# A change to a kernel

A Trainium2 kernel in raw Bass. Each change is traced through the code before it is run; then its result is given, and at the end why.

## The inputs

The reference program's inputs, by name, type and shape:

~~~text
x: float32 [8, 64, 64, 192]
L0_conv_w_q: float32 [192, 24]
L0_conv_w_k: float32 [192, 24]
L0_conv_w_v: float32 [192, 24]
L0_conv_w_o: float32 [24, 192]
L0_conv_gamma: float32 []
L1_conv_norm_w: float32 [192]
L1_conv_norm_b: float32 [192]
L1_conv_sel_w1: float32 [16, 4]
L1_conv_sel_b1: float32 [16]
L1_conv_sel_w2: float32 [4, 16]
L1_conv_sel_b2: float32 [4]
L1_conv_fc1_w: float32 [384, 192]
L1_conv_fc1_b: float32 [384]
L1_conv_conv_w: float32 [384, 1, 3]
L1_conv_conv_b: float32 [384]
L1_conv_fc2_w: float32 [192, 384]
L1_conv_fc2_b: float32 [192]
~~~

## The kernel

This version passes the check below. Parts that the changes do not touch are left out, as marked.

~~~python
import concourse.bass as bass
from concourse import mybir
from contextlib import ExitStack
F32 = mybir.dt.float32
F32R = mybir.dt.float32r
I32 = mybir.dt.int32
ALU = mybir.AluOpType
ACT = mybir.ActivationFunctionType
AX = mybir.AxisListType
P = 128
B, HH, WW, C = 8, 64, 64, 192
L = HH * WW
HC = C // 2
D = C // 8
DIN = 2 * C
M1 = DIN // P
CH = 512
NCH = L // CH
TC = CH // P
NT = L // P
G = 32
WARM = 4
RW = CH // WW
NQ = NT // WARM
PS_SLOTS = 8
LN_EPS = 1e-5
OW = C + 1
QT = 4
AHEAD = 5 * QT
PAIRS = NT * QT
N_STEPS = 15
N_SETUP = 7 + M1 + 2 + 2 + 1
N_DIR = 17
def conv_seq_two_layers(nc, x, wqkv, wo, gamma, nwb, nwc, nbc, nb0, sw1, sb1, sw2, sb2,
                        fc1, fc1b, cw, cb, fc2, fc2b, consts, out):
    ctx = ExitStack()
    with ctx:
        def sb(name, shape, dt=F32):
            return ctx.enter_context(nc.sbuf_tensor(name, shape, dt))
        def sem(name):
            return ctx.enter_context(nc.semaphore(name))
# ... lines 42 to 45 left out
        WQKV = sb("WQKV", [HC, 2, 3 * G])
        WO = sb("WO", [P, OW])
        gam = sb("gam", [P, 1])
        NWB = sb("NWB", [P, C])
        NWC = sb("NWC", [HC, 2])
        NBC = sb("NBC", [HC, 2])
# ... lines 52 to 54 left out
        CW = sb("CW", [P, M1, 3])
        CB = sb("CB", [P, M1])
# ... lines 57 to 62 left out
        RANK = sb("RANK", [1, 4])
        nbm = sb("nbm", [P, 1])
        XL = sb("XL", [P, 2, TC, C])
        XTC = sb("XTC", [HC, 2, 2, CH])
        QA = sb("QA", [P, L], F32R)
        KA = sb("KA", [P, L], F32R)
        VT = sb("VT", [G, 2, CH])
        V = sb("V", [P, NT, G])
        QC = sb("QC", [P, 5 * P], F32R)
        MP = sb("MP", [P, 5, QT])
        NM = sb("NM", [P, TC])
        PE_ = sb("PE_", [P, PS_SLOTS, CH])
        PVS = sb("PVS", [P, CH])
        XR = sb("XR", [P, TC, C])
        RS = sb("RS", [P, 2])
        X1 = sb("X1", [P, NT, C])
        ST = sb("ST", [P, TC, 6])
        CST = sb("CST", [P, 5, TC])
        TMP = sb("TMP", [P, 6, TC])
        nmr = sb("nmr", [P, TC])
        rstd = sb("rstd", [P, TC])
        XN = sb("XN", [P, TC, C])
        GW = sb("GW", [P, TC, C])
        GS = sb("GS", [P, NT])
        GG = sb("GG", [P, NT])
        DV = sb("DV", [P, NT])
        SA = sb("SA", [P, 2])
        XNT = sb("XNT", [HC, 2, L])
        HB = sb("HB", [P, 2, M1, CH + 2])
        T = sb("T", [P, 2, M1, CH])
        SC = sb("SC", [1, 4])
        HID = sb("HID", [1, 16])
        LG = sb("LG", [1, 4, 16])
        LO = sb("LO", [1, 4])
        MX = sb("MX", [1, 1])
        EQ = sb("EQ", [1, 4])
        DF = sb("DF", [1, 1])
        DI = sb("DI", [1, 1], I32)
        PS = ctx.enter_context(nc.psum_tensor("PS", [P, 8, CH], F32))
# ... lines 102 to 111 left out
        high_done = sem("high_done")
        low_done = sem("low_done")
        vt_done = sem("vt_done")
        v_ready = sem("v_ready")
        vzero = sem("vzero")
        parts_copied = [sem(f"parts_copied{i}") for i in range(NCH // 2)]
        q5_loaded = sem("q5_loaded")
        qt_loaded = [sem(f"qt_loaded{k}") for k in range(4)]
        s1_done = sem("s1_done")
        max_done = sem("max_done")
        nm_ready = sem("nm_ready")
        m4_moved = sem("m4_moved")
        mrow_done = sem("mrow_done")
        qm_ready = sem("qm_ready")
        s2_done = sem("s2_done")
        exp_done = sem("exp_done")
        pv_done = sem("pv_done")
        pvs_ready = sem("pvs_ready")
        xr_loaded = sem("xr_loaded")
        o_done = sem("o_done")
        rs_ready = sem("rs_ready")
        x1_ready = sem("x1_ready")
        bn_done = sem("bn_done")
        pool_step = sem("pool_step")
# ... lines 136 to 141 left out
        xnt_a = sem("xnt_a")
# ... lines 143 to 165 left out
            (CB[:, :], cb), (W2[:, :, :], fc2), (B2[:, :], fc2b), (SW1[:, :, :], sw1), (SB1[:, :], sb1),
            (SW2[:, :, :], sw2), (SB2[:, :], sb2), (RANK[:, :], consts[3, 0:1, 0:4]),
        ]
        NW = len(loads)
        def score_bank(j, t):
            return (4, 5, 0, 1)[t % 4] if isinstance(j, int) and j == NCH - 1 else 4 + t % 2
        def carry(engine):
            engine.sem_inc(carried, 1)
        @block.sync
        def _(sp):
            for dst, src in loads:
                sp.dma_start(dst, src).then_inc(wload, 16)
            def chunk_of(tensor, b, c):
                return tensor[bass.ds(b, 1), :, bass.ds(c * TC, TC), :].rearrange("a p i c -> (a p) i c")
            def load_x(n, c):
                sp.wait_ge(xt_done, n * NCH + (c + 1))
                carry(sp)
                sp.dma_start(XL[:, c % 2], chunk_of(x_t, n, c)).then_inc(xl_loaded[c % 2], 16)
            def copy_parts(n, i):
                sp.wait_ge(low_done, n * NCH + (2 * i + 4))
                carry(sp)
                cols = slice(i * 2 * CH, (i + 1) * 2 * CH)
                for dst, g, s in ((QA, 1, 0), (QA, 3, 2), (KA, 2, 0), (KA, 3, 1)):
                    sp.dma_start(dst[g * G:(g + 1) * G, cols].bitcast(F32),
                                 dst[s * G:(s + 1) * G, cols].bitcast(F32)).then_inc(parts_copied[i], 16)
            def first_tiles(n):
                sp.wait_ge(parts_copied[0], n * 64 + 64)
                sp.dma_start(QC[:, :].bitcast(F32), QA[:, 0:5 * P].bitcast(F32)).then_inc(q5_loaded, 16)
            def prepare(n):
                for c in range(2, NCH):
                    load_x(n, c)
                    if c % 2 == 0 and c >= 4:
                        copy_parts(n, c // 2 - 2)
                    if c == 5:
                        first_tiles(n)
                for i in (NCH // 2 - 2, NCH // 2 - 1):
                    copy_parts(n, i)
            def load_query(tile, k, tiles=1):
                sp.dma_start(QC[:, k * P:(k + tiles) * P].bitcast(F32),
                             QA[:, bass.ds(tile * P, tiles * P)].bitcast(F32)).then_inc(qt_loaded[k], 16)
            def first_window(b):
                sp.wait_ge(s1_done, b * PAIRS + AHEAD)
                for t in range(5, 9):
                    load_query(t, t % 4)
            def residual(b, j):
                sp.wait_ge(x1_ready, b * (2 * NCH) + j * 2 + 2)
                sp.dma_start(XR[:, :, :], chunk_of(x_t, b, j)).then_inc(xr_loaded, 16)
            def attend(b, j, tiles):
                for k in range(tiles):
                    sp.wait_ge(s1_done, b * PAIRS + j * (4 * QT) + (AHEAD + (k + 1) * QT))
                    load_query(j * 4 + (9 + k), (k + 1) % 4)
                    if k == 1:
                        residual(b, j)
                if tiles < 2:
                    residual(b, j)
            def attention(b):
                with sp.Fori(0, NCH - 3) as j:
                    attend(b, j, 4)
                attend(b, NCH - 3, 3)
                attend(b, NCH - 2, 0)
                attend(b, NCH - 1, 0)
            def store(b, c):
                sp.wait_ge(out_ready, b * NCH + c + 2)
                sp.dma_start(chunk_of(out_t, b, c), X1[:, bass.ds(c * TC, TC), :]).then_inc(stored, 16)
            load_x(0, 0)
            load_x(0, 1)
            prepare(0)
            first_window(0)
            with sp.Fori(0, B - 1) as b:
                attention(b)
                load_x(b + 1, 0)
# ... lines 237 to 244 left out
            with sp.Fori(0, NCH) as c:
                store(B - 1, c)
            sp.wait_ge(stored, 16 * NCH * B + 16)
        @block.gpsimd
        def _(pool):
# ... lines 250 to 256 left out
            def statistics(b, c):
                n = b * (NCH * N_STEPS) + c * N_STEPS
                step = [0]
                def op(*parts):
                    for out, x, y, how in parts:
                        step[0] += 1
                        pool.tensor_tensor(out, x, y, how).then_inc(pool_step, 1)
                    pool.wait_ge(pool_step, n + step[0])
                pool.wait_ge(bn_done, b * (2 * NCH) + c * 2 + 2)
                pool.wait_ge(xn_ready, b * NT + c * TC + 1)
                msum, mdiff, vsum, a, y, w = (TMP[:, k, :] for k in range(6))
                op((mdiff, ST[:, :, 1], ST[:, :, 4], ALU.subtract), (vsum, ST[:, :, 2], ST[:, :, 5], ALU.add))
# ... lines 269 to 278 left out
            def weigh(b, c):
                pool.wait_ge(xn_ready, b * NT + c * TC + (TC + 1))
                pool.wait_ge(gs_ready, b * NCH + c + 1)
                pool.tensor_tensor(GW[:, :, :], XN[:, :, :], NWB[:, :].unsqueeze(1).broadcast_to([P, TC, C]),
                                   ALU.mult).then_inc(gw_ready, 1)
                xv = X1[:, bass.ds(c * TC, TC), :]
                pool.tensor_tensor(xv, xv, B2[:, :].unsqueeze(1).broadcast_to([P, TC, C]), ALU.add).then_inc(x1b_ready, 1)
            def attention(b):
                with pool.Fori(0, NCH - 1) as c:
                    statistics(b, c)
                    weigh(b, c)
# ... lines 290 to 297 left out
        def _(act):
# ... lines 299 to 303 left out
            def copy_xt(n, c):
                act.wait_ge(xt_done, n * NCH + (c + 3))
                act.wait_ge(proj_done, n * NCH + (c + 1))
                nc.scalar.activation(XTC[:, c % 2, 0, :], PS[0:HC, 2 * (c % 2), :], ACT.Copy).then_inc(xtc_a, 1)
            def high_parts(n, c):
                act.wait_ge(proj_done, n * NCH + (c + 3))
                cols = slice(c * CH, (c + 1) * CH)
                nc.scalar.activation(VT[:, c % 2, :], PS[2 * G:3 * G, 4 + c % 2, :], ACT.Copy)
                nc.scalar.activation(QA[0:G, cols], PS[0:G, 4 + c % 2, :], ACT.Copy)
                nc.scalar.activation(KA[G:2 * G, cols], PS[G:2 * G, 4 + c % 2, :], ACT.Copy).then_inc(high_done, 1)
            def copy_sums(b, j):
                act.wait_ge(pv_done, b * (NCH * NQ) + j * NQ + (NQ + 2))
                act.wait_ge(o_done, b * (2 * NCH) + j * 2 + 2)
                nc.scalar.activation(PVS[:, :], PS[:, 6, :], ACT.Copy).then_inc(pvs_ready, 1)
            def copy_xnt(b, c, k):
                act.wait_ge(xnt_done, b * (2 * NCH) + c * 2 + (k + 3))
                nc.scalar.activation(XNT[:, k, bass.ds(c * CH, CH)], PS[0:HC, 7, :], ACT.Copy).then_inc(xnt_a, 1)
            def normalise(b, j, t):
                if t == 0:
                    act.wait_ge(rstd_ready, b * NCH + j + 2)
                    act.wait_ge(xnt_done, b * (2 * NCH) + j * 2 + 2)
                    act.wait_ge(gw_ready, b * NCH + j + 1)
                nc.scalar.activation(XN[:, t, :], X1[:, bass.ds(j * TC + t, 1), :].rearrange("p a c -> p (a c)"),
                                     ACT.Identity, bias=nmr[:, t:t + 1], scale=rstd[:, t:t + 1]).then_inc(xn_ready, 1)
            def turn(b, n):
                if b is not None:
                    copy_sums(b, NCH - 1)
                if n is not None:
                    copy_xt(n, 0)
                for c in range(NCH):
                    if n is not None:
                        if c < NCH - 1:
                            copy_xt(n, c + 1)
                        high_parts(n, c)
                    if b is not None:
                        if c == 3:
                            for t in range(TC):
                                normalise(b, NCH - 1, t)
                        if c in (4, 5):
                            copy_xnt(b, NCH - 1, c - 4)
            def maximum_row(b, j):
                act.wait_ge(mrow_done, b * NCH + j + 1)
                nc.scalar.activation(QA[0:1, bass.ds(j * CH, CH)], PS[0:1, 7, :], ACT.Copy).then_inc(qm_ready, 1)
            def attend(b, j, with_max, with_out):
                for t in range(NT):
                    if t % WARM == 0:
                        act.wait_ge(pv_done, b * (NCH * NQ) + j * NQ + (t // WARM + 1))
                    act.wait_ge(s2_done, b * (NCH * NT) + j * NT + (t + 1))
                    nc.scalar.activation(PE_[:, t % PS_SLOTS, :], PS[:, score_bank(j, t), :], ACT.Exp).then_inc(exp_done, 1)
                    if with_out:
                        if t == 3:
                            copy_sums(b, j - 1)
                        if t in range(17, 17 + TC):
                            normalise(b, j - 1, t - 17)
                        if t in (22, 26):
                            copy_xnt(b, j - 1, 0 if t == 22 else 1)
                    if with_max and t == 30:
                        maximum_row(b, j + 1)
            def attention(b):
                maximum_row(b, 0)
                attend(b, 0, True, False)
                with act.Fori(1, NCH - 1) as j:
                    attend(b, j, True, True)
                attend(b, NCH - 1, False, True)
            def hidden_chunk(b, c, s):
                act.wait_ge(conv_done, b * NCH + c + 1)
                for m in range(M1):
                    act.wait_ge(fc1_done, b * (NCH * M1) + c * M1 + (m + 1))
                    nc.scalar.activation(HB[:, s, m, 1:CH + 1], PS[:, 3 + m, :], ACT.Identity,
                                         bias=FB1[:, m:m + 1]).then_inc(h_ready, 1)
            def middle_tap(b, c, s):
                act.wait_ge(fc2_done, b * (2 * NCH) + c * 2 + 2)
                act.wait_ge(h_ready, b * (NCH * M1) + c * M1 + 2 * M1)
                for m in range(M1):
                    ins = nc.scalar.activation(T[:, s, m, :], HB[:, s, m, 1:CH + 1], ACT.Identity,
                                               bias=CB[:, m:m + 1], scale=CW[:, m, 1:2])
                ins.then_inc(mid_ready, 1)
            def gelu(b, c, s):
                act.wait_ge(conv_done, b * NCH + c + 3)
                nc.scalar.activation(T[:, s], T[:, s], ACT.Gelu).then_inc(gelu_done, 1)
            def feed_forward(b):
                hidden_chunk(b, 0, 0)
                middle_tap(b, 0, 0)
                hidden_chunk(b, 1, 1)
                with act.Fori(0, NCH // 2 - 1) as i:
                    for u in range(2):
                        gelu(b, i * 2 + u, u)
                        middle_tap(b, i * 2 + (u + 1), 1 - u)
                        hidden_chunk(b, i * 2 + (u + 2), u)
                gelu(b, NCH - 2, 0)
                middle_tap(b, NCH - 1, 1)
                gelu(b, NCH - 1, 1)
# ... lines 396 to 404 left out
        def _(dve):
            dve.wait_ge(wload, 16 * NW)
            nc.vector.tensor_scalar(WO[:, 0:C], WO[:, 0:C], gam[:, 0:1], None, ALU.mult).then_inc(setup, 1)
            nc.vector.tensor_reduce(nbm[:, :], NB0[:, :], AX.X, ALU.add).then_inc(wprep, 1)
            dve.wait_ge(wprep, 1)
            nc.vector.tensor_scalar(nbm[:, :], nbm[:, :], 1.0 / C, None, ALU.mult).then_inc(setup, 1)
            dve.wait_ge(wb1, 1)
            for k in range(2):
                nc.vector.tensor_scalar(W1[:, k, :], W1[:, k, :], NWC[:, k:k + 1], None, ALU.mult).then_inc(setup, 1)
            dve.sem_inc(setup, 1)
            dve.wait_ge(setup, N_SETUP)
            def copy_xt(n, c):
                dve.wait_ge(xt_done, n * NCH + (c + 3))
                dve.wait_ge(proj_done, n * NCH + (c + 1))
                nc.vector.tensor_copy(XTC[:, c % 2, 1, :], PS[0:HC, 2 * (c % 2) + 1, :]).then_inc(xtc_v, 1)
            def low_parts(n, c):
                cols = slice(c * CH, (c + 1) * CH)
                dve.wait_ge(high_done, n * NCH + (c + 1))
                nc.vector.tensor_tensor(QA[2 * G:3 * G, cols], PS[0:G, 4 + c % 2, :], QA[0:G, cols].bitcast(F32),
                                        ALU.subtract)
                nc.vector.scalar_tensor_tensor(KA[0:G, cols], PS[G:2 * G, 4 + c % 2, :], ident[G:2 * G, G:G + 1],
                                               KA[G:2 * G, cols].bitcast(F32), ALU.add, ALU.subtract).then_inc(low_done, 1)
            def copy_v(n, c):
                dve.wait_ge(vt_done, n * NCH + (c + 1))
                nc.vector.tensor_copy(V[:, c * TC:(c + 1) * TC, 0:D],
                                      PS[:, 6, 0:TC * G].rearrange("p (t e) -> p t e", e=G)[:, :, 0:D]).then_inc(v_ready, 1)
            def take_max(b, unit, tile, quarter, bank):
                dve.wait_ge(s1_done, b * PAIRS + unit + 1)
                if isinstance(quarter, int):
                    where = MP[:, tile, quarter:quarter + 1]
                else:
                    where = MP[:, tile, bass.ds(quarter, 1)]
                nc.vector.tensor_reduce(where, PS[:, bank:bank + 2, :], AX.XY, ALU.max).then_inc(max_done, 1)
            def join_max(b, j, units):
                dve.wait_ge(max_done, b * PAIRS + units + 2)
                nc.vector.tensor_reduce(NM[:, :], MP[:, 0:TC, :], AX.X, ALU.max, negate=True).then_inc(nm_ready, 1)
            def add_layer0(b, j, h):
                n = b * (2 * NCH) + j * 2
                if h == 0:
                    dve.wait_ge(xr_loaded, b * (16 * NCH) + j * 16 + 16)
                    dve.wait_ge(stored, b * (16 * NCH) + 16)
                dve.wait_ge(o_done, n + (h + 3))
                ov = PS[:, 7, 0:2 * OW].rearrange("p (t c) -> p t c", c=OW)
                nc.vector.reciprocal(RS[:, :], ov[:, :, C]).then_inc(rs_ready, 1)
                dve.wait_ge(rs_ready, n + (h + 1))
                for t in range(2):
                    ins = nc.vector.scalar_tensor_tensor(
                        X1[:, bass.ds(j * TC + (2 * h + t), 1), :].rearrange("p a c -> p (a c)"),
                        ov[:, t, 0:C], RS[:, t:t + 1], XR[:, 2 * h + t, :], ALU.mult, ALU.add)
                ins.then_inc(x1_ready, 1)
            def token_statistics(b, j, h):
                if h == 0:
                    dve.wait_ge(rstd_ready, b * NCH + j + 1)
                dve.wait_ge(x1_ready, b * (2 * NCH) + j * 2 + (h + 3))
                carry(dve)
                for t in range(2):
                    ins = nc.vector.bn_stats(ST[:, 2 * h + t, :],
                                             X1[:, bass.ds(j * TC + (2 * h + t), 1), :].rearrange("p a c -> p (a c)"))
                ins.then_inc(bn_done, 1)
            def sum_weighted(b, j):
                dve.wait_ge(gw_ready, b * NCH + j + 2)
                nc.vector.tensor_reduce(GS[:, bass.ds(j * TC, TC)], GW[:, :, :], AX.X, ALU.add).then_inc(gs_ready, 1)
            def attend(b, j, units, with_out):
                for u in range(max(units, 1)):
                    if u < units:
                        take_max(b, j * (4 * QT) + (AHEAD + u), (u // QT + 1) % 4, u % QT, 2 * (u % 2))
                    if with_out:
                        if u == 2 or units == 0:
                            add_layer0(b, j - 1, 0)
                        if u == 3 or units == 0:
                            token_statistics(b, j - 1, 0)
                        if u == 4 or units == 0:
                            add_layer0(b, j - 1, 1)
                            token_statistics(b, j - 1, 1)
                        if u == min(14, units - 1) or units == 0:
                            sum_weighted(b, j - 1)
                    if u == 3 * QT - 1:
                        join_max(b, j + 1, j * (4 * QT) + (AHEAD + 3 * QT))
                        dve.wait_ge(nm_ready, b * NCH + j + 2)
            def attention(b):
                attend(b, 0, 4 * QT, False)
                with dve.Fori(1, NCH - 2) as j:
                    attend(b, j, 4 * QT, True)
                attend(b, NCH - 2, 3 * QT, True)
                attend(b, NCH - 1, 0, True)
            step = [0]
            def link(b, ins):
                step[0] += 1
                ins.then_inc(dir_step, 1)
                dve.wait_ge(dir_step, b * N_DIR + step[0])
            def gradient_input(b):
                dve.wait_ge(gs_ready, b * NCH + (NCH + 1))
                nc.vector.tensor_scalar(GG[:, :], GS[:, :], 1.0 / C, nbm[:, 0:1], ALU.mult, ALU.add).then_inc(g_ready, 1)
            def gradient_sums(b):
                step[0] = 0
                dve.wait_ge(diff_done, b + 1)
                link(b, nc.vector.tensor_copy(DV[:, :], PS[:, 7, NT:2 * NT]))
                link(b, nc.vector.tensor_tensor(DV[:, 0:NT - 1], PS[:, 7, NT + 1:2 * NT], DV[:, 0:NT - 1], ALU.subtract))
                link(b, nc.vector.tensor_reduce(SA[:, 0:1], PS[:, 7, 0:NT], AX.X, ALU.add, apply_absolute_value=True))
                link(b, nc.vector.tensor_reduce(SA[:, 1:2], DV[:, 0:NT - 1], AX.X, ALU.add, apply_absolute_value=True))
                dve.sem_inc(sa_ready, 1)
# ... lines 506 to 525 left out
            def turn(b, n):
                if n is not None:
                    copy_xt(n, 0)
                for c in range(NCH):
                    if n is not None:
                        if c < NCH - 1:
                            copy_xt(n, c + 1)
                        low_parts(n, c)
                        if c >= 1:
                            copy_v(n, c - 1)
                    if b is not None:
                        if c in (0, 1):
                            add_layer0(b, NCH - 1, c)
                            token_statistics(b, NCH - 1, c)
                        if c == 5:
                            sum_weighted(b, NCH - 1)
                            gradient_input(b)
                        if c == 6:
                            gradient_sums(b)
                        if c == 7:
                            choose_direction(b)
                if n is not None:
                    copy_v(n, NCH - 1)
            def halos(b, c, s):
                dve.wait_ge(h_ready, b * (NCH * M1) + c * M1 + 2 * M1)
                nc.vector.tensor_copy(HB[:, 1 - s, :, CH + 1:CH + 2], HB[:, s, :, 1:2])
                nc.vector.tensor_copy(HB[:, s, :, 0:1], HB[:, 1 - s, :, CH:CH + 1]).then_inc(halo, 1)
                dve.wait_ge(halo, b * (NCH + 1) + c + 1)
            def first_tap(b, c, s):
                dve.wait_ge(mid_ready, b * NCH + c + 1)
                for m in range(M1):
                    ins = nc.vector.scalar_tensor_tensor(T[:, s, m, :], HB[:, s, m, 0:CH], CW[:, m, 0:1], T[:, s, m, :],
                                                         ALU.mult, ALU.add)
                ins.then_inc(tap, 1)
            def last_tap(b, c, s):
                dve.wait_ge(tap, b * NCH + c + 1)
                for m in range(M1):
                    ins = nc.vector.scalar_tensor_tensor(T[:, s, m, :], HB[:, s, m, 2:CH + 2], CW[:, m, 2:3], T[:, s, m, :],
                                                         ALU.mult, ALU.add)
                ins.then_inc(conv_done, 1)
            def add_layer1(b, c):
                dve.wait_ge(x1b_ready, b * NCH + c + 1)
                for h in range(2):
                    dve.wait_ge(fc2_done, b * (2 * NCH) + c * 2 + (h + 5))
                    xv = X1[:, bass.ds(c * TC + 2 * h, 2), :]
                    ins = nc.vector.tensor_tensor(xv, PS[:, 6 + h, 0:2 * C].rearrange("p (t c) -> p t c", c=C), xv, ALU.add)
                ins.then_inc(out_ready, 1)
            def ahead(n, quarter, tiles):
                if n is not None:
                    for k in tiles:
                        take_max(n, quarter * 5 + k, k, quarter, 0)
            def end_ahead(n):
                if n is not None:
                    join_max(n, 0, AHEAD)
                    dve.wait_ge(nm_ready, n * NCH + 1)
                    nc.vector.tensor_copy(MP[:, 0, :], MP[:, 4, :]).then_inc(m4_moved, 1)
                    dve.wait_ge(m4_moved, n + 1)
            def feed_forward(b, n):
                nc.vector.memset(HB[:, 0, :, 0:1], 0.0).then_inc(halo, 1)
                ahead(n, 0, (0, 1, 2, 3, 4))
                halos(b, 1, 1)
                first_tap(b, 0, 0)
                last_tap(b, 0, 0)
                with dve.Fori(0, NCH // 2 - 1) as i:
                    for u in range(2):
                        ahead(n, i + 1, (0,) if u == 0 else (3,))
                        halos(b, i * 2 + (u + 2), u)
                        first_tap(b, i * 2 + (u + 1), 1 - u)
                        ahead(n, i + 1, (1,) if u == 0 else (4,))
                        last_tap(b, i * 2 + (u + 1), 1 - u)
                        ahead(n, i + 1, (2,) if u == 0 else ())
                        add_layer1(b, i * 2 + u)
                end_ahead(n)
                nc.vector.memset(HB[:, 1, :, CH + 1:CH + 2], 0.0).then_inc(halo, 1)
                dve.wait_ge(halo, b * (NCH + 1) + NCH + 1)
                first_tap(b, NCH - 1, 1)
                last_tap(b, NCH - 1, 1)
                add_layer1(b, NCH - 2)
                add_layer1(b, NCH - 1)
            turn(None, 0)
            for q in range(QT):
                ahead(0, q, range(5))
            end_ahead(0)
            with dve.Fori(0, B - 1) as b:
                attention(b)
                turn(b, b + 1)
                feed_forward(b, b + 1)
            attention(B - 1)
            turn(B - 1, None)
            feed_forward(B - 1, None)
        @block.tensor
        def _(pe):
# ... lines 618 to 648 left out
            def v_by_key(n, c):
                pe.wait_ge(high_done, n * NCH + (c + 1))
                pe.wait_ge(v_ready, n * NCH + (c + 1))
                for t in range(TC):
                    ins = nc.tensor.matmul(PS[:, 6, t * G:(t + 1) * G], VT[:, c % 2, t * P:(t + 1) * P],
                                           ident[0:G, 0:G], start=True, stop=True)
                ins.then_inc(vt_done, 1)
            def scores_for_max(b, unit, slot, quarter, bank, free):
                pe.wait_ge(max_done, b * PAIRS + unit + free)
                for h in range(2):
                    if isinstance(quarter, int):
                        keys = KA[:, (2 * quarter + h) * CH:(2 * quarter + h + 1) * CH]
                    else:
                        keys = KA[:, bass.ds(quarter * (2 * CH) + h * CH, CH)]
                    ins = nc.tensor.matmul(PS[:, bank + h, :], QC[:, slot * P:(slot + 1) * P], keys, start=True, stop=True)
                ins.then_inc(s1_done, 1)
            def maximum_row(b, j):
                pe.wait_ge(nm_ready, b * NCH + j + 1)
                for t in range(TC):
                    ins = nc.tensor.transpose(PS[0:1, 7, t * P:(t + 1) * P], NM[:, t:t + 1], ident[:, :])
                ins.then_inc(mrow_done, 1)
            def output_projection(b, j, h):
                if h == 0:
                    pe.wait_ge(pvs_ready, b * NCH + j + 2)
                pe.wait_ge(x1_ready, b * (2 * NCH) + j * 2 + (h + 2))
                for t in range(2):
                    ins = nc.tensor.matmul(PS[:, 7, t * OW:(t + 1) * OW], PVS[:, (2 * h + t) * P:(2 * h + t + 1) * P],
                                           WO[:, :], start=True, stop=True)
                ins.then_inc(o_done, 1)
            def transpose_xn(b, j, k):
                if k == 0:
                    pe.wait_ge(x1_ready, b * (2 * NCH) + j * 2 + 4)
                    pe.wait_ge(xn_ready, b * NT + j * TC + (TC + 1))
                else:
                    pe.wait_ge(xnt_a, b * (2 * NCH) + j * 2 + 1)
                for t in range(TC):
                    ins = nc.tensor.transpose(PS[0:HC, 7, t * P:(t + 1) * P], XN[:, t, k * HC:(k + 1) * HC], ident[:, :])
                ins.then_inc(xnt_done, 1)
            def sums_quad(b, j, q):
                pe.wait_ge(exp_done, b * (NCH * NT) + j * NT + (WARM * q + WARM + 2))
                if q == 0:
                    pe.wait_ge(pvs_ready, b * NCH + j + 1)
                for g in range(WARM):
                    t = WARM * q + g
                    ins = nc.tensor.matmul(PS[g * G:(g + 1) * G, 6, :], V[:, t, :], PE_[:, t % PS_SLOTS, :],
                                           start=(q == 0), stop=(q == NQ - 1))
                ins.then_inc(pv_done, 1)
            def attend(b, j, units, with_out):
                pe.wait_ge(qm_ready, b * NCH + j + 1)
                def maxima(u):
                    if u < units:
                        if u % QT == 0:
                            slot = (u // QT + 1) % 4
                            per = 7 if slot else 6
                            pe.wait_ge(qt_loaded[slot], b * (16 * per) + j * 16 + 16)
                        scores_for_max(b, j * (4 * QT) + (AHEAD + u), (u // QT + 1) % 4, u % QT, 2 * (u % 2), 1)
                for q in range(NQ):
                    for g in range(WARM):
                        t = WARM * q + g
                        if units or t < 2:
                            pe.wait_ge(exp_done, b * (NCH * NT) + j * NT + (t + 1))
                        elif t < 4:
                            pe.wait_ge(max_done, b * PAIRS + (PAIRS + 2))
                        else:
                            pe.wait_ge(exp_done, b * (NCH * NT) + j * NT + (t - 1))
                        nc.tensor.matmul(PS[:, score_bank(j, t), :], KA[:, t * P:(t + 1) * P], QA[:, bass.ds(j * CH, CH)],
                                         start=True, stop=True).then_inc(s2_done, 1)
                        if g == 1:
                            maxima(2 * q)
                            if with_out and q in (1, 2):
                                output_projection(b, j - 1, q - 1)
                            if with_out and q in (5, 6):
                                transpose_xn(b, j - 1, q - 5)
                            if q == NQ - 1 and units:
                                if with_out:
                                    pe.wait_ge(xnt_a, b * (2 * NCH) + j * 2)
                                maximum_row(b, j + 1)
                            maxima(2 * q + 1)
                    if q >= 1:
                        sums_quad(b, j, q - 1)
                    elif with_out:
                        sums_quad(b, j - 1, NQ - 1)
            def attention(b):
                pe.wait_ge(v_ready, b * NCH + (NCH + 1))
                maximum_row(b, 0)
                attend(b, 0, 4 * QT, False)
                with pe.Fori(1, NCH - 2) as j:
                    attend(b, j, 4 * QT, True)
                attend(b, NCH - 2, 3 * QT, True)
                attend(b, NCH - 1, 0, True)
                sums_quad(b, NCH - 1, NQ - 1)
            def turn(b, n):
                if n is not None:
                    transpose_x(n, 0)
                for c in range(NCH):
                    if n is not None:
                        if c < NCH - 1:
                            transpose_x(n, c + 1)
                        project(n, c)
                        if c >= 1:
                            v_by_key(n, c - 1)
                    if b is not None:
                        if c in (0, 1):
                            output_projection(b, NCH - 1, c)
                        if c in (4, 5):
                            transpose_xn(b, NCH - 1, c - 4)
                        if c == 6:
                            pe.wait_ge(g_ready, b + 1)
                            pe.wait_ge(xnt_a, b * (2 * NCH) + 2 * NCH)
                            nc.tensor.matmul(PS[:, 7, 0:NT], wdiff[:, :], GG[:, :], start=True, stop=True)
                            nc.tensor.matmul(PS[:, 7, NT:2 * NT], swap[:, :], GG[:, :],
                                             start=True, stop=True).then_inc(diff_done, 1)
                        if c == 7:
                            pe.wait_ge(sa_ready, b + 1)
                            nc.tensor.matmul(PS[:, 7, 0:2], mean_w[:, :], SA[:, :], start=True, stop=True).then_inc(mean_done, 1)
                if n is not None:
                    v_by_key(n, NCH - 1)
            def feed_forward(b, n):
                if n is not None:
                    pe.wait_ge(xtc_a, n * NCH + (NCH + 2))
                    pe.wait_ge(xtc_v, n * NCH + (NCH + 2))
                    pe.wait_ge(low_done, n * NCH + (NCH + 2))
                    pe.wait_ge(v_ready, n * NCH + (NCH + 1))
                pe.wait_ge(dir_ready, b * 2 + 2)
                carry(pe)
                direction = pe.value_load(DI[0:1, 0:1], min_val=0, max_val=15)
                def ahead(quarter, tiles):
                    if n is not None:
                        for k in tiles:
                            scores_for_max(n, quarter * 5 + k, k, quarter, 0, 2)
                def hidden(c):
                    def products(view, place, apart=False):
                        for m in range(M1):
                            pe.wait_ge(h_ready, b * (NCH * M1) + c * M1 + (m + 1))
                            if apart:
                                carry(pe)
                            for k in range(2):
                                ins = nc.tensor.matmul(place(m), W1[:, k, m * P:(m + 1) * P], view(k),
                                                       start=(k == 0), stop=(k == 1))
                            ins.then_inc(fc1_done, 1)
                    def bank(m):
                        return PS[:, 3 + m, :]
                    def columns(first):
                        return lambda k: XNT[:, k, :].rearrange("p (h w) -> p w h", w=WW)[:, bass.ds(first, RW), :]
                    with pe.If(direction >= 8):
                        products(lambda k: XNT[:, k, bass.ds(c * CH, CH)], bank)
                    with pe.Else():
                        with pe.If(direction >= 2):
                            products(columns(c * RW), bank)
                        with pe.Else():
                            products(columns((NCH - 1 - c) * RW),
                                     lambda m: bank(m).rearrange("p (w h) -> p w h", h=HH)[:, ::-1, :], True)
                        pe.nop()
                    pe.nop()
                def project_out(c, s, between=()):
                    pe.wait_ge(gelu_done, b * NCH + c + 1)
                    pe.wait_ge(out_ready, b * NCH + c + 1)
                    for h in range(2):
                        for t in range(2):
                            for m in range(M1):
                                ins = nc.tensor.matmul(PS[:, 6 + h, t * C:(t + 1) * C],
                                                       T[:, s, m, (2 * h + t) * P:(2 * h + t + 1) * P], W2[:, m, :],
                                                       start=(m == 0), stop=(m == M1 - 1))
                        ins.then_inc(fc2_done, 1)
                        if h < len(between):
                            ahead(*between[h])
                hidden(0)
                if n is not None:
                    for copied in parts_copied:
                        pe.wait_ge(copied, n * 64 + 64)
                    pe.wait_ge(q5_loaded, n * 16 + 16)
                ahead(0, (0, 1, 2))
                hidden(1)
                ahead(0, (3, 4))
                with pe.Fori(0, NCH // 2 - 1) as i:
                    hidden(i * 2 + 2)
                    ahead(i + 1, (0,))
                    project_out(i * 2, 0, ((i + 1, (1,)), (i + 1, (2,))))
                    hidden(i * 2 + 3)
                    ahead(i + 1, (3,))
                    project_out(i * 2 + 1, 1, ((i + 1, (4,)),))
                project_out(NCH - 2, 0)
                project_out(NCH - 1, 1)
                pe.wait_ge(out_ready, b * NCH + (NCH + 1))
                pe.wait_ge(h_ready, b * (NCH * M1) + (NCH * M1 + M1))
            turn(None, 0)
            pe.wait_ge(xtc_a, NCH + 2)
            pe.wait_ge(xtc_v, NCH + 2)
            for copied in parts_copied:
                pe.wait_ge(copied, 64)
            pe.wait_ge(q5_loaded, 16)
            for q in range(QT):
                for k in range(5):
                    scores_for_max(0, q * 5 + k, k, q, 0, 2)
            with pe.Fori(0, B - 1) as b:
                attention(b)
                turn(b, b + 1)
                feed_forward(b, b + 1)
            attention(B - 1)
            turn(B - 1, None)
            feed_forward(B - 1, None)
def kernel(**inputs):
    import numpy as np
# ... lines 852 to 854 left out
    def halves(w):
        return np.ascontiguousarray(w.reshape(2, HC, -1).transpose(1, 0, 2))
    def tiles(w):
        return np.ascontiguousarray(w.reshape(M1, P, -1).transpose(1, 0, 2))
    def rows(w):
        return np.ascontiguousarray(np.broadcast_to(w.reshape(1, -1), (P, w.size)))
# ... lines 861 to 886 left out
    for name, v in arrays.items():
        v = np.ascontiguousarray(v)
        given[f"in_{name}"] = v
        args[name] = nc.dram_tensor(f"in_{name}", v.shape, mybir.dt.from_np(v.dtype), kind="ExternalInput").ap()
    out = nc.dram_tensor("out_x", (B, L, C), F32, kind="ExternalOutput").ap()
# ... lines 892 to 895 left out
~~~

## The check

Each version is built for the chip and then run in the instruction-level simulator with its race detector on. The run must end, and the outputs must be finite and agree with the reference within bounds. A version can fail by a data race, a semaphore race, a deadlock, NaN or inf, wrong values, a read of memory that it has not written, or a refusal by the build. The simulator fills memory that was never written with NaN and refuses most reads of bytes that still belong to an earlier tile.

## Change 1, to the kernel above

~~~diff
--- before.py
+++ after.py
@@ -26,7 +26,8 @@
 LN_EPS = 1e-5
 OW = C + 1
 QT = 4
-AHEAD = 5 * QT
+FIRST = TC + 2
+AHEAD = FIRST * QT
 PAIRS = NT * QT
 N_STEPS = 15
 N_SETUP = 7 + M1 + 2 + 2 + 1
@@ -68,8 +69,8 @@
         KA = sb("KA", [P, L], F32R)
         VT = sb("VT", [G, 2, CH])
         V = sb("V", [P, NT, G])
-        QC = sb("QC", [P, 5 * P], F32R)
-        MP = sb("MP", [P, 5, QT])
+        QC = sb("QC", [P, FIRST * P], F32R)
+        MP = sb("MP", [P, FIRST, QT])
         NM = sb("NM", [P, TC])
         PE_ = sb("PE_", [P, PS_SLOTS, CH])
         PVS = sb("PVS", [P, CH])
@@ -115,12 +116,12 @@
         v_ready = sem("v_ready")
         vzero = sem("vzero")
         parts_copied = [sem(f"parts_copied{i}") for i in range(NCH // 2)]
-        q5_loaded = sem("q5_loaded")
+        first_loaded = sem("first_loaded")
         qt_loaded = [sem(f"qt_loaded{k}") for k in range(4)]
         s1_done = sem("s1_done")
         max_done = sem("max_done")
         nm_ready = sem("nm_ready")
-        m4_moved = sem("m4_moved")
+        early_moved = sem("early_moved")
         mrow_done = sem("mrow_done")
         qm_ready = sem("qm_ready")
         s2_done = sem("s2_done")
@@ -169,6 +170,8 @@
         NW = len(loads)
         def score_bank(j, t):
             return (4, 5, 0, 1)[t % 4] if isinstance(j, int) and j == NCH - 1 else 4 + t % 2
+        def ahead_bank(quarter, k):
+            return (0, 2, 0, 6, 0, 6)[k] if isinstance(quarter, int) and quarter == 0 else 0
         def carry(engine):
             engine.sem_inc(carried, 1)
         @block.sync
@@ -190,7 +193,7 @@
                                  dst[s * G:(s + 1) * G, cols].bitcast(F32)).then_inc(parts_copied[i], 16)
             def first_tiles(n):
                 sp.wait_ge(parts_copied[0], n * 64 + 64)
-                sp.dma_start(QC[:, :].bitcast(F32), QA[:, 0:5 * P].bitcast(F32)).then_inc(q5_loaded, 16)
+                sp.dma_start(QC[:, :].bitcast(F32), QA[:, 0:FIRST * P].bitcast(F32)).then_inc(first_loaded, 16)
             def prepare(n):
                 for c in range(2, NCH):
                     load_x(n, c)
@@ -205,7 +208,7 @@
                              QA[:, bass.ds(tile * P, tiles * P)].bitcast(F32)).then_inc(qt_loaded[k], 16)
             def first_window(b):
                 sp.wait_ge(s1_done, b * PAIRS + AHEAD)
-                for t in range(5, 9):
+                for t in range(FIRST, FIRST + 4):
                     load_query(t, t % 4)
             def residual(b, j):
                 sp.wait_ge(x1_ready, b * (2 * NCH) + j * 2 + 2)
@@ -213,7 +216,7 @@
             def attend(b, j, tiles):
                 for k in range(tiles):
                     sp.wait_ge(s1_done, b * PAIRS + j * (4 * QT) + (AHEAD + (k + 1) * QT))
-                    load_query(j * 4 + (9 + k), (k + 1) % 4)
+                    load_query(j * 4 + (FIRST + 4 + k), (FIRST + k) % 4)
                     if k == 1:
                         residual(b, j)
                 if tiles < 2:
@@ -221,7 +224,7 @@
             def attention(b):
                 with sp.Fori(0, NCH - 3) as j:
                     attend(b, j, 4)
-                attend(b, NCH - 3, 3)
+                attend(b, NCH - 3, 2)
                 attend(b, NCH - 2, 0)
                 attend(b, NCH - 1, 0)
             def store(b, c):
@@ -353,11 +356,11 @@
                     if with_out:
                         if t == 3:
                             copy_sums(b, j - 1)
-                        if t in range(17, 17 + TC):
-                            normalise(b, j - 1, t - 17)
-                        if t in (22, 26):
-                            copy_xnt(b, j - 1, 0 if t == 22 else 1)
-                    if with_max and t == 30:
+                        if t in (17, 19, 21, 23):
+                            normalise(b, j - 1, (t - 17) // 2)
+                        if t in (26, 30):
+                            copy_xnt(b, j - 1, 0 if t == 26 else 1)
+                    if with_max and t == 22:
                         maximum_row(b, j + 1)
             def attention(b):
                 maximum_row(b, 0)
@@ -467,7 +470,7 @@
             def attend(b, j, units, with_out):
                 for u in range(max(units, 1)):
                     if u < units:
-                        take_max(b, j * (4 * QT) + (AHEAD + u), (u // QT + 1) % 4, u % QT, 2 * (u % 2))
+                        take_max(b, j * (4 * QT) + (AHEAD + u), (u // QT + FIRST) % 4, u % QT, 2 * (u % 2))
                     if with_out:
                         if u == 2 or units == 0:
                             add_layer0(b, j - 1, 0)
@@ -475,17 +478,18 @@
                             token_statistics(b, j - 1, 0)
                         if u == 4 or units == 0:
                             add_layer0(b, j - 1, 1)
+                        if u == 5 or units == 0:
                             token_statistics(b, j - 1, 1)
                         if u == min(14, units - 1) or units == 0:
                             sum_weighted(b, j - 1)
-                    if u == 3 * QT - 1:
-                        join_max(b, j + 1, j * (4 * QT) + (AHEAD + 3 * QT))
+                    if u == 2 * QT - 1:
+                        join_max(b, j + 1, j * (4 * QT) + (AHEAD + 2 * QT))
                         dve.wait_ge(nm_ready, b * NCH + j + 2)
             def attention(b):
                 attend(b, 0, 4 * QT, False)
                 with dve.Fori(1, NCH - 2) as j:
                     attend(b, j, 4 * QT, True)
-                attend(b, NCH - 2, 3 * QT, True)
+                attend(b, NCH - 2, 2 * QT, True)
                 attend(b, NCH - 1, 0, True)
             step = [0]
             def link(b, ins):
@@ -573,27 +577,27 @@
             def ahead(n, quarter, tiles):
                 if n is not None:
                     for k in tiles:
-                        take_max(n, quarter * 5 + k, k, quarter, 0)
+                        take_max(n, quarter * FIRST + k, k, quarter, ahead_bank(quarter, k))
             def end_ahead(n):
                 if n is not None:
                     join_max(n, 0, AHEAD)
                     dve.wait_ge(nm_ready, n * NCH + 1)
-                    nc.vector.tensor_copy(MP[:, 0, :], MP[:, 4, :]).then_inc(m4_moved, 1)
-                    dve.wait_ge(m4_moved, n + 1)
+                    nc.vector.tensor_copy(MP[:, 0:FIRST - TC, :], MP[:, TC:FIRST, :]).then_inc(early_moved, 1)
+                    dve.wait_ge(early_moved, n + 1)
             def feed_forward(b, n):
                 nc.vector.memset(HB[:, 0, :, 0:1], 0.0).then_inc(halo, 1)
-                ahead(n, 0, (0, 1, 2, 3, 4))
+                ahead(n, 0, range(FIRST))
                 halos(b, 1, 1)
                 first_tap(b, 0, 0)
                 last_tap(b, 0, 0)
                 with dve.Fori(0, NCH // 2 - 1) as i:
                     for u in range(2):
-                        ahead(n, i + 1, (0,) if u == 0 else (3,))
+                        ahead(n, i + 1, (3 * u,))
                         halos(b, i * 2 + (u + 2), u)
                         first_tap(b, i * 2 + (u + 1), 1 - u)
-                        ahead(n, i + 1, (1,) if u == 0 else (4,))
+                        ahead(n, i + 1, (3 * u + 1,))
                         last_tap(b, i * 2 + (u + 1), 1 - u)
-                        ahead(n, i + 1, (2,) if u == 0 else ())
+                        ahead(n, i + 1, (3 * u + 2,))
                         add_layer1(b, i * 2 + u)
                 end_ahead(n)
                 nc.vector.memset(HB[:, 1, :, CH + 1:CH + 2], 0.0).then_inc(halo, 1)
@@ -604,7 +608,7 @@
                 add_layer1(b, NCH - 1)
             turn(None, 0)
             for q in range(QT):
-                ahead(0, q, range(5))
+                ahead(0, q, range(FIRST))
             end_ahead(0)
             with dve.Fori(0, B - 1) as b:
                 attention(b)
@@ -662,6 +666,10 @@
                         keys = KA[:, bass.ds(quarter * (2 * CH) + h * CH, CH)]
                     ins = nc.tensor.matmul(PS[:, bank + h, :], QC[:, slot * P:(slot + 1) * P], keys, start=True, stop=True)
                 ins.then_inc(s1_done, 1)
+            def scores_ahead(n, quarter, tiles):
+                for k in tiles:
+                    scores_for_max(n, quarter * FIRST + k, k, quarter, ahead_bank(quarter, k),
+                                   1 if isinstance(quarter, int) and quarter == 0 else 2)
             def maximum_row(b, j):
                 pe.wait_ge(nm_ready, b * NCH + j + 1)
                 for t in range(TC):
@@ -670,6 +678,7 @@
             def output_projection(b, j, h):
                 if h == 0:
                     pe.wait_ge(pvs_ready, b * NCH + j + 2)
+                    pe.wait_ge(xnt_a, b * (2 * NCH) + j * 2)
                 pe.wait_ge(x1_ready, b * (2 * NCH) + j * 2 + (h + 2))
                 for t in range(2):
                     ins = nc.tensor.matmul(PS[:, 7, t * OW:(t + 1) * OW], PVS[:, (2 * h + t) * P:(2 * h + t + 1) * P],
@@ -678,6 +687,10 @@
             def transpose_xn(b, j, k):
                 if k == 0:
                     pe.wait_ge(x1_ready, b * (2 * NCH) + j * 2 + 4)
+                    if isinstance(j, int):
+                        pe.wait_ge(qm_ready, b * NCH + NCH)
+                    else:
+                        pe.wait_ge(qm_ready, b * NCH + j + 3)
                     pe.wait_ge(xn_ready, b * NT + j * TC + (TC + 1))
                 else:
                     pe.wait_ge(xnt_a, b * (2 * NCH) + j * 2 + 1)
@@ -697,11 +710,10 @@
                 pe.wait_ge(qm_ready, b * NCH + j + 1)
                 def maxima(u):
                     if u < units:
+                        slot = (u // QT + FIRST) % 4
                         if u % QT == 0:
-                            slot = (u // QT + 1) % 4
-                            per = 7 if slot else 6
-                            pe.wait_ge(qt_loaded[slot], b * (16 * per) + j * 16 + 16)
-                        scores_for_max(b, j * (4 * QT) + (AHEAD + u), (u // QT + 1) % 4, u % QT, 2 * (u % 2), 1)
+                            pe.wait_ge(qt_loaded[slot], b * (16 * len(range(FIRST + u // QT, NT, 4))) + j * 16 + 16)
+                        scores_for_max(b, j * (4 * QT) + (AHEAD + u), slot, u % QT, 2 * (u % 2), 1)
                 for q in range(NQ):
                     for g in range(WARM):
                         t = WARM * q + g
@@ -717,12 +729,12 @@
                             maxima(2 * q)
                             if with_out and q in (1, 2):
                                 output_projection(b, j - 1, q - 1)
-                            if with_out and q in (5, 6):
-                                transpose_xn(b, j - 1, q - 5)
-                            if q == NQ - 1 and units:
+                            if q == 5 and units:
                                 if with_out:
-                                    pe.wait_ge(xnt_a, b * (2 * NCH) + j * 2)
+                                    pe.wait_ge(x1_ready, b * (2 * NCH) + j * 2 + 2)
                                 maximum_row(b, j + 1)
+                            if with_out and q in (6, 7):
+                                transpose_xn(b, j - 1, q - 6)
                             maxima(2 * q + 1)
                     if q >= 1:
                         sums_quad(b, j, q - 1)
@@ -734,7 +746,7 @@
                 attend(b, 0, 4 * QT, False)
                 with pe.Fori(1, NCH - 2) as j:
                     attend(b, j, 4 * QT, True)
-                attend(b, NCH - 2, 3 * QT, True)
+                attend(b, NCH - 2, 2 * QT, True)
                 attend(b, NCH - 1, 0, True)
                 sums_quad(b, NCH - 1, NQ - 1)
             def turn(b, n):
@@ -768,14 +780,16 @@
                     pe.wait_ge(xtc_a, n * NCH + (NCH + 2))
                     pe.wait_ge(xtc_v, n * NCH + (NCH + 2))
                     pe.wait_ge(low_done, n * NCH + (NCH + 2))
+                    pe.wait_ge(parts_copied[0], n * 64 + 64)
+                    pe.wait_ge(first_loaded, n * 16 + 16)
+                    scores_ahead(n, 0, (0, 1))
                     pe.wait_ge(v_ready, n * NCH + (NCH + 1))
                 pe.wait_ge(dir_ready, b * 2 + 2)
                 carry(pe)
                 direction = pe.value_load(DI[0:1, 0:1], min_val=0, max_val=15)
                 def ahead(quarter, tiles):
                     if n is not None:
-                        for k in tiles:
-                            scores_for_max(n, quarter * 5 + k, k, quarter, 0, 2)
+                        scores_ahead(n, quarter, tiles)
                 def hidden(c):
                     def products(view, place, apart=False):
                         for m in range(M1):
@@ -812,21 +826,23 @@
                         ins.then_inc(fc2_done, 1)
                         if h < len(between):
                             ahead(*between[h])
+                if n is not None:
+                    pe.wait_ge(max_done, n * PAIRS + (2 + 2))
                 hidden(0)
+                ahead(0, (2, 3))
+                hidden(1)
+                ahead(0, (4, 5))
                 if n is not None:
-                    for copied in parts_copied:
+                    for copied in parts_copied[1:]:
                         pe.wait_ge(copied, n * 64 + 64)
-                    pe.wait_ge(q5_loaded, n * 16 + 16)
-                ahead(0, (0, 1, 2))
-                hidden(1)
-                ahead(0, (3, 4))
+                        carry(pe)
                 with pe.Fori(0, NCH // 2 - 1) as i:
                     hidden(i * 2 + 2)
                     ahead(i + 1, (0,))
                     project_out(i * 2, 0, ((i + 1, (1,)), (i + 1, (2,))))
                     hidden(i * 2 + 3)
                     ahead(i + 1, (3,))
-                    project_out(i * 2 + 1, 1, ((i + 1, (4,)),))
+                    project_out(i * 2 + 1, 1, ((i + 1, (4,)), (i + 1, (5,))))
                 project_out(NCH - 2, 0)
                 project_out(NCH - 1, 1)
                 pe.wait_ge(out_ready, b * NCH + (NCH + 1))
@@ -834,12 +850,11 @@
             turn(None, 0)
             pe.wait_ge(xtc_a, NCH + 2)
             pe.wait_ge(xtc_v, NCH + 2)
-            for copied in parts_copied:
-                pe.wait_ge(copied, 64)
-            pe.wait_ge(q5_loaded, 16)
+            pe.wait_ge(v_ready, NCH + 1)
+            pe.wait_ge(first_loaded, 16)
             for q in range(QT):
-                for k in range(5):
-                    scores_for_max(0, q * 5 + k, k, q, 0, 2)
+                pe.wait_ge(parts_copied[q], 64)
+                scores_ahead(0, q, range(FIRST))
             with pe.Fori(0, B - 1) as b:
                 attention(b)
                 turn(b, b + 1)
~~~

### Trace

1. The hunks in order.
- Constants: FIRST = TC+2 = 6, AHEAD = 24. QC is 6*128 columns and MP is 6 rows.
- Renames: first_loaded and early_moved.
- ahead_bank: banks 0, 2, 0, 6, 0, 6 for quarter 0.
- SP: first_tiles, first_window, the attend slots, and `attend(b, NCH - 3, 2)`.
- ACT: normalise at t = 17, 19, 21, 23; copy_xnt at 26 and 30; maximum_row at 22.
- DVE attend: slot from FIRST, second token_statistics at u=5, join at u=7, and 8 units for NCH-2.
- DVE ahead and end_ahead: six tiles, two rows moved.
- PE: scores_ahead; new waits in output_projection (xnt_a) and transpose_xn (qm_ready); qt_loaded counts; maximum_row at q=5; transposes at q=6, 7.
- PE feed_forward and startup: waits moved.

2. Unit totals per image are 24 ahead, 16 for j=0, 5*16 for j=1..5 and 8 for j=6, giving 128 = PAIRS. Tiles 6..31 are 26 tiles, or 104 units. First-window tiles 6..9 go to slots 2, 3, 0, 1. The loop loads 10..29, and the last call loads 30 and 31. The lengths of `range(FIRST + u // QT, NT, 4)` are 7, 7, 6, 6, which match loads per slot. For j=6 the seventh load of slots 2 and 3 is awaited. These counts agree.

3. Is a QC slot overwritten early? Tile 10 enters slot 2 after s1_done >= 24+4, the count once tile 6 has been scored. first_tiles reads QA columns 0..767, inside parts_copied[0], which covers 0..1023. QC grows by 512 bytes per partition and MP by 16, a small growth. No fault here.

4. Quarter-0 banks. With free=1, unit k needs units up to k-2 reduced, since max_done carries two initial counts: join_max awaits `units + 2`. Unit 2 reuses bank 0 after unit 0, unit 3 takes banks 6/7, unit 4 waits for unit 2, and unit 5 for unit 3. Unit 1 uses banks 2/3, and hidden writes 3..5 after `pe.wait_ge(max_done, n * PAIRS + (2 + 2))`, so unit 1 has been read. project_out writes banks 6/7 after unit 6, whose free=2 wait covers all six units. At startup the v_ready wait frees bank 6. All of these are ordered.

5. MP rows: tiles 4 and 5 move from rows 4, 5 to rows 0, 1 after nm_ready. In attend j, tiles 4j+6 and 4j+7 fill rows 2, 3 by u=7. The join awaits j*16+24+8+2 and precedes unit 8, which rewrites row 0. Correct operands for the maximum.

6. Bank 7 in attend j: the projections at q=1, 2 are read by add_layer0. maximum_row at q=5 awaits x1_ready 2j+2, which is both halves of j-1 with the two initial counts. The transpose at q=6 awaits qm_ready (j-1)+3 = j+2, the row of chunk j+1. The integer calls await 8, the final count for the image. Bank 7 is ordered.

7. Does the earlier maximum_row fit the other engines in the middle loop, say j=3? PE at q=5, g=1 has issued scores t=0..21 and awaits nm_ready 5. DVE reaches join_max at u=7. Its earlier work is add_layer0 at u=2, 4 and token_statistics at u=3, 5. These need o_done from q=1, 2 and the statistics of chunk 1, from the previous trip. sum_weighted comes at u=14, after the join. ACT then passes t=22, normalises through t=23, and Pool weighs. This trip runs through.

8. Same question for j = NCH-2 = 6, where units is now 8. The line `if u == min(14, units - 1) or units == 0:` gives min(14, 7) = 7, so sum_weighted(b, 5) falls at u=7. In the loop body it stands before `if u == 2 * QT - 1:`, which is also u=7. DVE therefore executes `dve.wait_ge(gw_ready, b * NCH + j + 2)` with j=5, value 7 for b=0, before issuing the join that raises nm_ready to 8.

9. Who supplies gw_ready 7? weigh(0, 5) on Pool. The initial count is one: normalise awaits `b * NCH + j + 1` for the previous weigh, while sum_weighted(j) needs j+2 for its own. weigh(0, 5) first awaits xn_ready 5*4+5 = 25. statistics awaits c*TC+1 before the chunk is normalised, so xn_ready carries one initial count. Thus 25 requires all four normalise calls of chunk 5, the last at ACT t=23.

10. Can ACT reach t=23? At t=22 with_max is true (`attend(b, j, True, True)` covers j=6), and maximum_row(b, 7) awaits mrow_done 8 before t=23. The exp of t=22 also needs s2_done for t=22. PE issues score 22 at q=5, g=2, after the g==1 block. That block has `if q == 5 and units:` with units=8, hence maximum_row(b, 7), beginning `pe.wait_ge(nm_ready, b * NCH + j + 1)` = 8. So PE stops with scores 0..21 issued, and ACT stops after t=21 with three normalise calls done.

11. Is there another source of nm_ready 8? Printed increments come only from join_max: one in end_ahead (j=0) and one per attend call of j=0 to 6, for j+1. The eighth is the join at j=6, u=7, behind the stopped DVE wait. If unseen setup had credited nm_ready, end_ahead's wait for `n * NCH + 1` before moving MP would not protect the read of MP; the exact use in maximum_row fits no credit. The cycle is: DVE awaits gw_ready; Pool awaits xn_ready; ACT awaits s2_done of t=22; PE awaits nm_ready; DVE owes nm_ready.

12. Did the earlier text avoid this? It had units=12, so sum_weighted and join both fell at u=11, but PE took the row at q=7 after score 29 and normalise ran at t=17..20. The weigh could finish without the join. The change moved the row to q=5 and the last normalise to t=23, which closes the loop. SP cannot break it: residual and load_query supply none of those counts.

13. Remaining places: copy_xnt at t=26 and 30 follows transposes issued after scores 25 and 29, and the PE score waits reach back only to exp t-2, so no second cycle appears. The new xnt_a wait in output_projection asks for copies made in the previous attend. choose_direction, project and parts of statistics are left out and do not bear on the cycle.

14. The certain fault is the four-link wait of steps 8 to 11, met in the first image at j=6 on every schedule, before any output is stored. No race or wrong value was found ahead of it. The forecast is that the run stops there in a deadlock.

Verdict before the run: it deadlocks (chance of passing: 3 in 100).

### Result

The version deadlocked.

~~~text
DeadlockException: Deadlock detected!
simulate(): machine quiescent with 15 timeline(s) still parked — deadlock:
  Core 0: PL waits for ACT, ACT waits for PE, PE waits for DVE, DVE waits for PL.
  The program has branches, so an instruction said to be still to come may never run.
  Core 0: PL is stuck at I-7324 (FusedRegOps, just before kernel.py:285): xn_ready (Sem142) is 24 and must be >= 25. ACT I-1169 (Activation, kernel.py:329) adds 1 on each pass of its loop, and ACT is stuck in that loop at I-1210; 23 more instructions would add to it.
  Core 0: ACT is stuck at I-1210 (Activation, kernel.py:355): s2_done (Sem131) is 214 and must be >= 215. PE I-4091 (Matmult, kernel.py:726) adds 1 on each pass of its loop, and PE is stuck in that loop at I-4959; 255 more instructions would add to it.
  Core 0: PE is stuck at I-4
~~~

## Trying a fix

Steps 8 to 11 found this cycle. PL's `xn_ready` 24 lacks normalise at t=23; ACT's `s2_done` 214 is 6*32+22, lacking score 22. PE's counts are cut off. The join must precede `sum_weighted`, keeping both the early row and the late normalise.

~~~diff
--- before.py
+++ after.py
@@ -481,9 +481,9 @@
                         if u == 5 or units == 0:
                             token_statistics(b, j - 1, 1)
-                        if u == min(14, units - 1) or units == 0:
-                            sum_weighted(b, j - 1)
                     if u == 2 * QT - 1:
                         join_max(b, j + 1, j * (4 * QT) + (AHEAD + 2 * QT))
                         dve.wait_ge(nm_ready, b * NCH + j + 2)
+                    if with_out and (u == min(14, units - 1) or units == 0):
+                        sum_weighted(b, j - 1)
             def attention(b):
                 attend(b, 0, 4 * QT, False)
~~~

At j=6 the join now comes before the wait for `gw_ready` 7, so PE can send the row and score 22, ACT can normalise, and Pool can supply `gw_ready` 7. Elsewhere the join and the sum fall at different u, or no join occurs; all counts and buffers are unchanged. The remaining risk is a race or deadlock in the moved feed-forward waits that the first stop hid. Their printed counts agree, so a pass is expected. Chance of passing: 87 in 100.

The patched version passed the check.

The pass confirms that placing `join_max` and its wait ahead of `sum_weighted` cures the cycle; the patched version was not run on a chip. The added `with_out` test keeps the sum's old condition after it left that block. The early row and the late `normalise` both stay, and only at j = 6 does the order of join and sum change. The same collision occurs at no other printed place.

## Why change 1 failed

The deciding rule comes from the code: a queue stopped at a wait cannot issue the later increment that the cycle needs. Before the change the sum also stood ahead of the join, but the weigh could finish without that join. On a chip (not run) the same waits are unsatisfiable, which the Trainium skill, "Debugging Trainium Hangs", lists as a usual cause of hangs.

The trace in hindsight. The forecast of a deadlock was right. Steps 8 to 10 decided it, and they hold. Step 11 leans on inference for the absence of an unseen credit on nm_ready; the message's link from PE to DVE fits it. The result settles that nothing was reported ahead of the deadlock. The patched version keeps the bank, slot and count changes of steps 2 to 6, so those closures agree with its pass in the simulator.

To carry over. When a change moves a consumer's wait earlier in one queue and its producer's turn in another, check the shortened last trip separately: there two branches can fall on the same index, and their textual order then decides whether the producer is reached before a wait that depends on it.
